# A change to a kernel

A Trainium2 kernel in raw Bass. Each change is traced through the code before it is run; then its result is given, and at the end why.

## The inputs

From the reference program:

~~~python
kernel_name = 'mk_xattn_ffn_d1_seqx_r8_2b48e6'
~~~

The reference program's inputs, by name, type and shape:

~~~text
x: float32 [4, 256, 256]
itok_BxS_13_99985: int32 [4, 256]
ctx_2048: float32 [4, 256, 256]
L0_ffn_gate_w: float32 [8, 256]
L0_ffn_expert_fc1: float32 [8, 176, 256]
L0_ffn_expert_fc2: float32 [8, 176, 256]
L0_ffn_expert_proj: float32 [8, 256, 176]
L0_ffn_shared_fc1: float32 [704, 256]
L0_ffn_shared_fc2: float32 [704, 256]
L0_ffn_shared_proj: float32 [256, 704]
L0_ffn_shared_gate_w: float32 [1, 256]
~~~

## The kernel

This version passes the check below. Parts that the changes do not touch are left out, as marked.

~~~python
from contextlib import ExitStack
import concourse.bass as bass
from concourse import mybir
ALU = mybir.AluOpType
ACT = mybir.ActivationFunctionType
AX = mybir.AxisListType
F32 = mybir.dt.float32
F32R = mybir.dt.float32r
BF16 = mybir.dt.bfloat16
I32 = mybir.dt.int32
U32 = mybir.dt.uint32
P = 128
D = 256
KD = D // P
TOK = 1024
NT = TOK // P
HALF = 512
TH = HALF // P
E1 = 4
F1 = 256
# ... lines 21 to 23 left out
FS = 704
NJ1 = E1 * F1 // P
NJS = -(-FS // P)
R = P // 2
WT = 3 * D
NB = F2 // 2
WU = KD * 2 * F2
# ... lines 31 to 38 stand in the diff
LAG = {"u1": 3, "us": 2}
RING = max(LAG.values()) + 1
# ... lines 41 to 62 stand in the diff
NG1 = 2 * E1
def downs():
# ... lines 65 to 71 stand in the diff
        u = max(u, end)
    return after
DOWNS = downs()
def group_of(u):
    return sum(ends_group(v) for v in range(u))
def first_of_group(u):
# ... lines 78 to 88 stand in the diff
    with ExitStack() as ctx:
        def sb(name, shape, dt):
            return ctx.enter_context(nc.sbuf_tensor(name, shape, dt))
        def sem(name):
            return ctx.enter_context(nc.semaphore(name))
        w_hi = sb("w_hi", [P, E2 * WX], F32R)
        w_lo = sb("w_lo", [P, E2 * WX], F32R)
        W1 = E1 * KD * F1
        w1_hi, w1_lo = [w[:, E2 * WX - W1:].rearrange("p (e k f) -> p e k f", e=E1, k=KD) for w in (w_hi, w_lo)]
        wx_hi, wx_lo = [w[:].rearrange("p (e c) -> p e c", e=E2) for w in (w_hi, w_lo)]
        ws_hi = sb("ws_hi", [P, NJS, WT], F32R)
        ws_lo = sb("ws_lo", [P, NJS, WT], F32R)
        g_raw = sb("g_raw", [P, KD, NG], F32)
        g_hl = sb("g_hl", [P, KD, 2, NG], F32R)
# ... lines 103 to 109 stand in the diff
        eid = sb("eid", [P, NT], F32)
        mask = sb("mask", [P, E1, NT], F32)
        work = sb("work", [P, 4, HALF], F32)
        sg = work[:, 0:2]
# ... lines 114 to 126 stand in the diff
        upper = sb("upper", [P, P], BF16)
        ones = sb("ones", [P, P], BF16)
        ones8 = sb("ones8", [P, E2], F32)
        half_neg = sb("half_neg", [P, TH], F32)
# ... lines 131 to 138 left out
        gs = sb("gs", [P, NT], F32)
        es = sb("es", [P, NT], F32)
        m8 = sb("m8", [P, NT, 8], F32)
        top = sb("top", [P, NT, 2], F32)
# ... lines 143 to 151 stand in the diff
        n_i = sb("n_i", [P, E2], I32)
        n_t = sb("n_t", [P, E2], F32)
# ... lines 154 to 156 left out
        place_f = sb("place_f", [P, 2, NT], F32)
# ... lines 158 to 179 stand in the diff
        g_ok = sem("g_ok")
        ve_ok = sem("ve_ok")
        rstd_ok = sem("rstd_ok")
        xn_ok = sem("xn_ok")
        z_ok = sem("z_ok")
        drained = sem("drained")
# ... lines 186 to 189 left out
        down_ok = sem("down_ok")
        y_free = sem("y_free")
        lg_ok = sem("lg_ok")
        exp_ok = sem("exp_ok")
# ... lines 194 to 201 stand in the diff
        up_ok = sem("up_ok")
# ... lines 203 to 205 left out
        hphi_ok = sem("hphi_ok")
# ... lines 207 to 222 stand in the diff
                raw = raw[:, 0:KD * F1].rearrange("p (k f) -> p k f", k=KD)
                return ctx_t[:, n], raw, w1_hi[:, n], w1_lo[:, n]
            if n < E1 + NJS:
                j = n - E1
# ... lines 227 to 236 stand in the diff
        @block.sync
        def _(sp):
            def load_x(h):
                for q in range(h * TH // 2, (h + 1) * TH // 2):
                    sp.dma_start(xs[:, 2 * q:2 * q + 2], xf[:, 2 * q:2 * q + 2]).then_inc(x_in[q], 16)
            load_x(0)
            for n in range(NSTG):
                if n >= NSTAGE:
                    split_done(sp, n - NSTAGE)
                src, dst, _, _ = stage_views(n)
                sp.dma_start(dst, src).then_inc(stage_in[n % NSTAGE], 16)
                if n == 0:
                    load_x(1)
# ... lines 250 to 275 stand in the diff
            nc.gpsimd.memset(ident[:], 0.0)
# ... lines 277 to 291 stand in the diff
                                    pattern=[[1, P]], channel_multiplier=-1).then_inc(consts, 1)
            def rstds(n):
                t = TH * (n % 2)
                pool.wait_ge(ve_ok, n + 1)
                nc.gpsimd.tensor_tensor(rstd[:, t:t + TH], ve[:, t:t + TH], half_neg[:],
                                        ALU.pow).then_inc(rstd_ok, 1)
            def split_lo(n):
# ... lines 299 to 312 stand in the diff
            split_lo(1)
            for i in range(len(STEPS)):
# ... lines 315 to 331 stand in the diff
                _, raw, hi, _ = stage_views(n)
                if n == LATE:
                    act.wait_ge(down_ok, 2 * NJ1)
                act.wait_ge(stage_in[n % NSTAGE], 16 * (n // NSTAGE + 1))
                nc.scalar.copy(hi, raw).then_inc(whi_ok, 1)
            split_hi(0)
            u = 0
            pending = []
            def split_h(v):
# ... lines 341 to 348 stand in the diff
                    n = t_index(i)
                    cols = slice(h * HALF, (h + 1) * HALF)
                    for k in range(KD):
                        nc.scalar.copy(xt_hi[:, k, cols], s[k][:]).then_inc(thi_ok, 1)
                    if n == 0:
                        split_hi(1)
                elif kind[0] == "u":
                    if u >= 2:
                        act.wait_ge(drained, UNITS[u - 2] + 1)
                    n = P - rows(u).start
# ... lines 359 to 365 stand in the diff
                if i == P_STEP + X1:
                    act.wait_ge(lg_ok, 1)
                    nc.scalar.activation(ee[:], lg[:], ACT.Exp)
                    nc.scalar.activation(top[:], tmp[:], ACT.Exp)
                    nc.scalar.activation(eg[:], logit[:, :, E2], ACT.Exp, scale=-1.0).then_inc(exp_ok, 1)
# ... lines 371 to 385 stand in the diff
                if j >= 2:
                    act.wait_ge(hp_ok, j - 1)
                nc.scalar.activation(sp_[:, j % 2], slot[j % 2][1][:, 0:F2], ACT.Silu).then_inc(sp_ok, 1)
            def hidden_hi(j):
# ... lines 390 to 396 stand in the diff
            rows_hi(1)
            for j in range(NX + 1):
                if j < NX:
                    gate_silu(j)
                if j + 2 < NX:
# ... lines 402 to 407 stand in the diff
            def link(ins):
                links[0] += 1
                ins.then_inc(chain, 1)
                dve.wait_ge(chain, links[0])
            def sums(n, tiles):
                for t in tiles:
                    if n < 2 and t % 2 == 0:
                        dve.wait_ge(x_in[t // 2], 16)
                    last = nc.vector.bn_stats(st[:, t], xs[:, t])
                return last
            def statistics(n, done=0):
                t0 = TH * (n % 2)
                link(sums(n, range(t0 + done, t0 + TH)))
                for t in range(t0, t0 + TH):
                    last = nc.vector.bn_aggr(mv[:, t], st[:, t])
                link(last)
                nc.vector.tensor_scalar(ve[:, t0:t0 + TH], mv[:, t0:t0 + TH, 1], EPS, None,
                                        ALU.add).then_inc(ve_ok, 1)
            def normalize(n):
# ... lines 427 to 429 left out
                for t in range(TH * (n % 2), TH * (n % 2) + TH):
                    nc.vector.tensor_scalar(xn[:, t, 0:D], xs[:, t], mv[:, t, 0:1], rstd[:, t:t + 1],
                                            ALU.subtract, ALU.mult).then_inc(xn_ok, 1)
            def masks():
                dve.wait_ge(ids_in, 16)
                link(nc.vector.tensor_scalar(eid[:], idt[:], float(VOCAB // E1), None, ALU.is_ge))
                for k in (2, 3):
                    link(nc.vector.scalar_tensor_tensor(eid[:], idt[:], float(k * (VOCAB // E1)), eid[:],
                                                        ALU.is_ge, ALU.add))
                for e in range(E1):
                    last = nc.vector.tensor_scalar(mask[:, e], eid[:], float(e), None, ALU.is_equal)
# ... lines 441 to 446 stand in the diff
                t = slice(h * TH, (h + 1) * TH)
                for n in range(h * TH, (h + 1) * TH):
                    last = nc.vector.max(m8[:, n], logit[:, n, 0:E2])
                link(last)
                for n in range(h * TH, (h + 1) * TH):
                    last = nc.vector.max_index(i8[:, n], m8[:, n], logit[:, n, 0:E2])
                link(last)
                link(nc.vector.tensor_copy(i8f[:, t], i8[:, t]))
                for k in range(2):
                    last = nc.vector.tensor_tensor(oh[:, k, t], iota8[:].unsqueeze(1).broadcast_to([P, TH, E2]),
# ... lines 457 to 471 stand in the diff
                                        ALU.subtract).then_inc(lg_ok, 1)
            def shared_gate():
                dve.wait_ge(exp_ok, 1)
# ... lines 475 to 490 stand in the diff
                    dve.wait_ge(y_free, g)
                for t in range(TH):
                    n = h * TH + t
                    y = ybanks[g % 2][t // 2][:, t % 2]
                    weight = mask[:, g % E1, n:n + 1] if g < NG1 else gs[:, n:n + 1]
                    ins = nc.vector.scalar_tensor_tensor(xs[:, n], y, weight, xs[:, n], ALU.mult, ALU.add)
                ins.then_inc(y_free, 1)
            statistics(0)
            sums(1, range(TH, TH + AHEAD))
            normalize(0)
# ... lines 501 to 507 stand in the diff
                    n = t_index(i)
                    cols = slice(h * HALF, (h + 1) * HALF)
                    for k in range(KD):
                        dve.wait_ge(thi_ok, KD * n + k + 1)
                        last = nc.vector.tensor_tensor(xt_lo[:, k, cols], s[k][:],
                                                       xt_hi[:, k, cols].bitcast(F32), ALU.subtract)
                    last.then_inc(drained, 1)
                    if n == 1:
                        masks()
                        dve.wait_ge(ghi_ok, 1)
                        nc.vector.tensor_tensor(g_lo, g_raw[:], g_hi.bitcast(F32),
                                                ALU.subtract).then_inc(g_ok, 1)
                if kind == "r":
# ... lines 521 to 523 left out
                    nc.vector.tensor_reduce(logit[:, h * TH:(h + 1) * TH],
                                            parts.rearrange("p t (s g) -> p t g s", s=2), AX.X,
                                            ALU.add).then_inc(drained, 1)
                    dve.wait_ge(drained, i + 1)
                    choose(h)
                elif kind == "p":
# ... lines 530 to 536 left out
                    nc.vector.tensor_tensor(place_e[:], s[0][:, 0:NT * E2].rearrange("p (t e) -> p t e", e=E2),
                                            start[:].unsqueeze(1).broadcast_to([P, NT, E2]),
                                            ALU.add).then_inc(drained, 1)
                    dve.wait_ge(drained, i + 1)
                    for k in range(2):
# ... lines 542 to 548 stand in the diff
                    if u >= 2:
                        dve.wait_ge(hlo_ok, u - 1)
                    nc.vector.tensor_tensor(hf[rows(u), u % 2], sg[rows(u), u % 2], b[rows(u)],
# ... lines 552 to 559 stand in the diff
                if i == T_STEPS[0]:
                    normalize(1)
                if i == P_STEP + X1:
                    exponents()
                if i == P_STEP + X1 + 1:
                    shared_gate()
                if i == P_STEP + X1 + 2:
                    tile_experts()
# ... lines 568 to 590 stand in the diff
                    dve.wait_ge(ht_ok, j - 1)
                nc.vector.tensor_tensor(hp[:, j % 2], sp_[:, j % 2], slot[j % 2][1][:, F2:2 * F2],
# ... lines 593 to 600 stand in the diff
                    dve.wait_ge(back[j % 3], 16 * (j // 3))
                nc.vector.tensor_copy(yp[:, j % 3], yb[j % 2][:, 0]).then_inc(yp_ok, 1)
            rows_lo(0)
# ... lines 604 to 611 stand in the diff
                if 1 <= j <= NX:
# ... lines 613 to 627 stand in the diff
                return nc.tensor.matmul(ps, lhs, rhs, start=start, stop=stop, skip_group_check=True)
            def down(u):
                kind, h, j = STEPS[UNITS[u]]
                pe.wait_ge(hhi_ok, u + 1)
# ... lines 632 to 637 stand in the diff
                    w_h, w_l = [a[rows(u), j, 2 * D:3 * D] for a in (ws_hi, ws_lo)]
                tiles = [(ybanks[g % 2][t // 2][:, t % 2], slice(t * P, t * P + P)) for t in range(TH)]
                for t, (y, cols) in enumerate(tiles):
                    add(y, h_hi[rows(u), u % RING, cols], w_h, start=first_of_group(u) and t % 2 == 0)
                    add(y, h_hi[rows(u), u % RING, cols], w_l)
                pe.wait_ge(hlo_ok, u + 1)
                for y, cols in tiles:
# ... lines 645 to 665 stand in the diff
                cols = slice(h * HALF, (h + 1) * HALF)
                if kind == "t":
                    n = t_index(i)
                    pe.wait_ge(xn_ok, TH * (n + 1))
                    for k in range(KD):
                        for t in range(TH):
                            last = nc.tensor.transpose(s[k][:, t * P:t * P + P], xn[:, h * TH + t, k * P:k * P + P],
                                                       ident[:])
                elif kind == "r":
                    pe.wait_ge(drained, T_STEPS[2 + h] + 1)
                    pe.wait_ge(g_ok, 1)
                    for t in range(TH):
                        at = h * HALF + t * P
                        for k in range(KD):
# ... lines 680 to 682 left out
                            last = nc.tensor.matmul(s[0][:, t * GW:t * GW + NG], xt_lo[:, k, at:at + P],
                                                    g_hi[:, k], start=False, stop=k == KD - 1,
                                                    skip_group_check=True)
                elif kind == "p":
                    pe.wait_ge(chosen_ok, 2)
                    flat = chosen[:].rearrange("p t e -> p (t e)")
                    nc.tensor.matmul(s[0][:, 0:NT * E2], upper[:], flat, start=True, stop=False, skip_group_check=True)
                    for d in range(1, NT):
                        nc.tensor.matmul(s[0][:, d * E2:NT * E2], ones[:], flat[:, 0:(NT - d) * E2],
# ... lines 692 to 697 stand in the diff
                        split_done(pe, j * P // F1)
                        banks = [[[a[:, j * P // F1, k, (j % 2) * P:(j % 2) * P + P] for a in (w1_hi, w1_lo)]
                                  for k in range(KD)]]
# ... lines 701 to 705 left out
                    for b, w in enumerate(banks):
                        for k in range(KD):
                            pe.wait_ge(thi_ok, KD * n + k + 1)
                            add(s[b][:], w[k][0], xt_hi[:, k, cols], start=k == 0)
                            add(s[b][:], w[k][1], xt_hi[:, k, cols])
                        pe.wait_ge(drained, T_STEPS[n] + 1)
# ... lines 712 to 725 stand in the diff
                    pe.wait_ge(hp_ok, j - 1)
# ... lines 727 to 737 stand in the diff
                if j >= 2:
                    pe.wait_ge(hplo_ok, j - 1)
                else:
                    pe.wait_ge(y_free, NG1 + 2)
                for b in range(2):
                    last = nc.tensor.transpose(slot[j % 2][2][0:NB, b * P:b * P + P], hp[:, j % 2, b * NB:(b + 1) * NB],
                                               ident[:])
                last.then_inc(ht_ok, 1)
            def down_x(j, e):
                pe.wait_ge(hphi_ok, j + 1)
                if j >= 2:
                    pe.wait_ge(yp_ok, j - 1)
                else:
                    pe.wait_ge(y_free, NG1 + 2)
# ... lines 752 to 763 stand in the diff
                if j < NX:
                    expert[j] = nc.tensor.snap(regs[j], min_val=0, max_val=E2 - 1)
                    up(j, expert[j])
                if j + 2 < NX:
                    rows_t(j + 2)
                if 1 <= j <= NX:
# ... lines 770 to 775 stand in the diff
    from concourse import mybir as mb
    from concourse.bass_utils import run_bass_kernel_spmd
    x = np.ascontiguousarray(inputs["x"]).reshape(TOK, D)
    ids = np.ascontiguousarray(inputs["itok_BxS_13_99985"]).reshape(TOK)
    ctx_t = np.ascontiguousarray(np.asarray(inputs["ctx_2048"]).reshape(E1, F1, KD, P).transpose(3, 0, 2, 1))
# ... lines 781 to 811 left out
~~~

## The check

Each version is built for the chip and then run in the instruction-level simulator with its race detector on. The run must end, and the outputs must be finite and agree with the reference within bounds. A version can fail by a data race, a semaphore race, a deadlock, NaN or inf, wrong values, a read of memory that it has not written, or a refusal by the build. The simulator fills memory that was never written with NaN and refuses most reads of bytes that still belong to an earlier tile.

## Change 1, to the kernel above

~~~diff
--- before.py
+++ after.py
@@ -31,8 +31,7 @@
 WD = 2 * D
 WX = WU + WD
 NX = 2 * TOK // P + E2 - 1
-ROW = D + 2
-OOB = 4096.0
+POST = 3
 GW = 32
 NG = 10
 EPS = 1e-5
@@ -41,22 +40,23 @@
 AHEAD = 3
 WARM = 50
 NSTAGE = 3
-CH = 4
-LOADS = [(c, min(CH, NX - c)) for c in range(0, NX, CH)]
-PAIR_LOADS = [(t, 2) for t in range(0, NT - 2, 2)] + [(t, 1) for t in range(NT - 2, NT)]
+RX = 6
+PAIR_LOADS = [(t, 2) for h in (1, 0) for t in range(h * TH, (h + 1) * TH, 2)]
 def schedule():
     h1 = [("u1", 0, j) for j in range(NJ1)], [("u1", 1, j) for j in range(NJ1)]
     sh = [("us", 0, j) for j in range(NJS)], [("us", 1, j) for j in range(NJS)]
     return ([("t", 0, 0)] + h1[0][:2] + [("t", 1, 0)] + h1[0][2:] + h1[1][:6] + [("t", 0, 0)] + h1[1][6:7] + [("r", 0, 0)] + h1[1][7:]
             + sh[0][:1] + sh[0][1:3] + [("t", 1, 0)] + sh[0][3:4] + [("r", 1, 0)] + sh[0][4:5]
-            + [("p", 0, 0)] + sh[0][5:] + sh[1])
+            + [("p", 0, 0)] + sh[0][5:] + sh[1][:1] + [("q", 0, 0)] + sh[1][1:])
 STEPS = schedule()
 UNITS = [i for i, s in enumerate(STEPS) if s[0][0] == "u"]
 T_STEPS = [i for i, s in enumerate(STEPS) if s[0] == "t"]
+E_AT = len(STEPS) - POST
+NPRE = len(UNITS) - POST
 P_STEP = STEPS.index(("p", 0, 0))
 def ends_group(u):
-    kind, _, j = STEPS[UNITS[u]]
-    return j % (F1 // P) == F1 // P - 1 if kind == "u1" else j == NJS - 1
+    kind, h, j = STEPS[UNITS[u]]
+    return j % (F1 // P) == F1 // P - 1 if kind == "u1" else j == NJS - 1 or (h, j) == (1, NJS - 1 - POST)
 def rows(u):
     return slice(R, P) if STEPS[UNITS[u]][0] == "us" and STEPS[UNITS[u]][2] == NJS - 1 else slice(0, P)
 GROUP_END = [u for u in range(len(UNITS)) if ends_group(u)]
@@ -65,7 +65,11 @@
     after, u, lag = [], 0, 0
     for i, (kind, _, _) in enumerate(STEPS):
         lag = LAG.get(kind, lag)
-        end = len(UNITS) if i == len(STEPS) - 1 else sum(s + lag <= i for s in UNITS)
+        end = sum(s + lag <= i for s in UNITS)
+        if i == E_AT - 1:
+            end = NPRE
+        if i == len(STEPS) - 1:
+            end = len(UNITS)
         if i == UNITS[E1 * F1 // P * 2]:
             end = E1 * F1 // P * 2
         after.append(list(range(u, max(u, end))))
@@ -78,11 +82,12 @@
     return u == 0 or ends_group(u - 1)
 def t_index(i):
     return sum(s[0] == "t" for s in STEPS[:i])
-LAST_RING = len(UNITS) - 3
+LAST_RING = NPRE - RING + 1
 NSTG = E1 + NJS + E2
 FIRST = 2
 SPLIT_UNITS = [0, 2, 3, 5, 6, 8, 9, 11, 12, 14, 16, 17, 18, 19, 20, 21]
 X1 = 1
+STORE_AFTER = 12, 14
 SPLITS = {UNITS[u]: FIRST + k for k, u in enumerate(SPLIT_UNITS)}
 NORM_STEP = {n: next(i for i, d in enumerate(DOWNS) if GROUP_END[E1 * (n - 1) - 1] in d) for n in (2, 3)}
 def program(nc, x, ids, ctx_t, ws, wx, gate, out):
@@ -103,7 +108,7 @@
         g_hi, g_lo = g_hl[:, :, 0], g_hl[:, :, 1]
         stage = sb("stage", [P, NSTAGE, WX], F32)
         xs = sb("xs", [P, NT, D], F32)
-        xn = sb("xn", [P, NT, ROW], F32)
+        xn = sb("xn", [P, NT, D], F32)
         xt_hi = sb("xt_hi", [P, KD, TOK], F32R)
         xt_lo = sb("xt_lo", [P, KD, TOK], F32R)
         idt = sb("idt", [P, NT], I32)
@@ -114,13 +119,12 @@
         hf = work[:, 2:4]
         h_hi = sb("h_hi", [P, RING, HALF], F32R)
         h_lo = sb("h_lo", [P, RING, HALF], F32R)
-        xr = sb("xr", [P, 2, CH, ROW], F32)
+        xr = sb("xr", [P, RX, D], F32)
         xp_hi, xp_lo = [a[:, :, 0:D].rearrange("p r (k n) -> p r k n", k=KD) for a in (h_hi, h_lo)]
         hp_hi, hp_lo = [a[0:NB, :, D:2 * D].rearrange("p r (b n) -> p r b n", b=2) for a in (h_hi, h_lo)]
         sp_ = sb("sp_", [P, 2, F2], F32)
         hp = sb("hp", [P, 2, F2], F32)
         yp = sb("yp", [P, 3, D], F32)
-        fill = sb("fill", [P, ROW], F32)
         ident = sb("ident", [P, P], F32)
         iota8 = sb("iota8", [P, E2], F32)
         iota_j = sb("iota_j", [P, NX, E2], F32)
@@ -143,9 +147,6 @@
         i8 = sb("i8", [P, NT, 8], U32)
         i8f = sb("i8f", [P, NT, 8], F32)
         prob = sb("prob", [P, NT, 2], F32)
-        first = sb("first", [P, NT], F32)
-        second = sb("second", [P, NT], F32)
-        wt = sb("wt", [P, NT, 2], F32)
         tmp = sb("tmp", [P, NT, 2], F32)
         oh = sb("oh", [P, 2, NT, E2], F32)
         chosen = sb("chosen", [P, NT, E2], BF16)
@@ -158,22 +159,29 @@
         place = sb("place", [P, 2, NT], I32)
         past = sb("past", [P, NX, E2], F32)
         te = sb("te", [P, NX], F32)
-        te2 = sb("te2", [P, NX], F32)
         te_i = sb("te_i", [P, NX], I32)
+        iota_p = work[:, 0, 0:P]
+        iota_b = sb("iota_b", [P, P], BF16)
+        val = sb("val", [P, 2, NT, 2], F32)
+        place_j = sb("place_j", [P, 2 * NT], F32)
+        place_p = sb("place_p", [P, 2 * NT], F32)
+        at_p = sb("at_p", [P, 2 * NT, P], BF16)
+        at_j = sb("at_j", [P, 2 * NT, NX], BF16)
+        at_v = sb("at_v", [P, 2 * NT, 2, NX], BF16)
+        row_f = sb("row_f", [P, NX], F32)
         row = sb("row", [P, NX], I32)
+        src = sb("src", [P, NX], I32)
         slot = [[ctx.enter_context(nc.psum_tensor(f"slot{i}_{b}", [P, HALF], F32)) for b in range(3)]
                 for i in range(2)]
         yb = [ctx.enter_context(nc.psum_tensor(f"y{b}", [P, 2, D], F32)) for b in range(TH // 2)]
         ybanks = [yb, [slot[i][2][:].rearrange("p (t d) -> p t d", t=2) for i in range(2)]]
-        rows_in = nc.dram_tensor("rows_in", (NX * P, ROW), F32).ap()
+        rows_in = nc.dram_tensor("rows_in", (TOK + 1, D), F32).ap()
         rows_out = nc.dram_tensor("rows_out", (2 * TOK, D), F32).ap()
         x_in = [sem(f"x_in{q}") for q in range(NT // 2)]
         g_in = sem("g_in")
         ids_in = sem("ids_in")
         stage_in = [sem(f"stage_in{i}") for i in range(NSTAGE)]
         consts = sem("consts")
-        fill_ok = sem("fill_ok")
-        filled = sem("filled")
         lo_ok = sem("lo_ok")
         whi_ok = sem("whi_ok")
         ghi_ok = sem("ghi_ok")
@@ -194,8 +202,10 @@
         chosen_ok = sem("chosen_ok")
         place_ok = sem("place_ok")
         tiles_ok = sem("tiles_ok")
+        hot_ok = sem("hot_ok")
+        src_ok = sem("src_ok")
         sent = sem("sent")
-        rows_ok = [sem(f"rows_ok{i}") for i in range(2)]
+        rows_ok = [sem(f"rows_ok{i}") for i in range(RX)]
         xt_ok = sem("xt_ok")
         xhi_ok = sem("xhi_ok")
         xlo_ok = sem("xlo_ok")
@@ -207,16 +217,19 @@
         hplo_ok = sem("hplo_ok")
         yd_ok = sem("yd_ok")
         yp_ok = sem("yp_ok")
-        row_ok = sem("row_ok")
         back = [sem(f"back{i}") for i in range(3)]
         pair_in = [sem(f"pair_in{t}") for t in range(NT)]
         chain = sem("chain")
+        scaled = sem("scaled")
         added = sem("added")
+        sum0_ok = sem("sum0_ok")
         out_ok = sem("out_ok")
         stored = sem("stored")
         xf = x.rearrange("(t p) d -> p t d", p=P)
         of = out.rearrange("(t p) d -> p t d", p=P)
         LATE = NSTG - -(-W1 // WX)
+        def ring(j):
+            return (NPRE + j % 3) % RING
         def stage_views(n):
             raw = stage[:, n % NSTAGE]
             if n < E1:
@@ -227,10 +240,11 @@
                 return ws[j], raw[:, 0:WT], ws_hi[:, j], ws_lo[:, j]
             e = n - E1 - NJS
             return wx[e], raw, wx_hi[:, e], wx_lo[:, e]
-        def pair_buf(q):
+        def pair_buf(t):
+            q = [t0 for t0, _ in PAIR_LOADS].index(t)
             if q < NSTAGE:
                 return stage[:, q, 0:4 * D].rearrange("p (t c) -> p t c", t=2)
-            return xr[:].rearrange("p b j c -> p (b j c)")[:, 0:4 * D].rearrange("p (t c) -> p t c", t=2)
+            return xr[:, 0:4].rearrange("p (t k) c -> p t (k c)", t=2)
         def split_done(eng, n):
             eng.wait_ge(lo_ok, n + 1)
         block = ctx.enter_context(nc.Block())
@@ -250,26 +264,26 @@
                     sp.dma_start(idt[:], ids).then_inc(ids_in, 16)
                 if n == 1:
                     sp.dma_start(g_raw[:], gate).then_inc(g_in, 16)
-                if n == 3:
-                    sp.wait_ge(fill_ok, 2)
-                    sp.dma_start(rows_in.rearrange("(j p) c -> p j c", p=P),
-                                 fill[:].unsqueeze(1).broadcast_to([P, NX, ROW])).then_inc(filled, 16)
-            sp.wait_ge(sent, 16 * 2 * NT)
-            for c, (j0, nj) in enumerate(LOADS):
-                if c >= 2:
-                    sp.wait_ge(xt_ok, LOADS[c - 1][0])
-                    sp.wait_ge(row_ok, LOADS[c - 1][0])
-                sp.dma_start(xr[:, c % 2, 0:nj], rows_in.rearrange("(j p) c -> p j c", p=P)[:, j0:j0 + nj])\
-                    .then_inc(rows_ok[c % 2], 16)
+                for h in range(2):
+                    if n == STORE_AFTER[h]:
+                        sp.wait_ge(xn_ok, (h + 3) * TH)
+                        t = h * TH
+                        sp.dma_start(rows_in[0:TOK].rearrange("(t p) d -> p t d", p=P)[:, t:t + TH],
+                                     xn[:, t:t + TH]).then_inc(sent, 16)
+            sp.dma_start(rows_in[TOK:TOK + 1], xn[0:1, 0]).then_inc(sent, 16)
             for i in range(3):
                 sp.wait_ge(back[i], 16 * len(range(i, NX, 3)))
             pairs = rows_out.rearrange("(t p k) d -> p t (k d)", p=P, k=2)
+            sp.wait_ge(xt_ok, NX)
             for t, n in PAIR_LOADS:
-                sp.dma_start(pair_buf(t // 2)[:, t % 2:t % 2 + n], pairs[:, t:t + n]).then_inc(pair_in[t], 16)
-            for t, n in PAIR_LOADS:
-                sp.wait_ge(out_ok, t + n)
-                sp.dma_start(of[:, t:t + n], xs[:, t:t + n]).then_inc(stored, 16)
-            sp.wait_ge(stored, 16 * len(PAIR_LOADS))
+                sp.dma_start(pair_buf(t), pairs[:, t:t + n]).then_inc(pair_in[t], 16)
+            for t in range(0, TH, 2):
+                sp.wait_ge(sum0_ok, 2 * (t + 2))
+                sp.dma_start(of[:, t:t + 2], xs[:, t:t + 2]).then_inc(stored, 16)
+            for t in range(TH, NT, 2):
+                sp.wait_ge(out_ok, t - TH + 2)
+                sp.dma_start(of[:, t:t + 2], xs[:, t:t + 2]).then_inc(stored, 16)
+            sp.wait_ge(stored, 16 * NT // 2)
         @block.gpsimd
         def _(pool):
             nc.gpsimd.memset(half_neg[:], -0.5)
@@ -277,15 +291,18 @@
             nc.gpsimd.memset(ones8[:], 1.0)
             nc.gpsimd.memset(ones[:], 1.0)
             nc.gpsimd.memset(upper[:], 1.0)
-            nc.gpsimd.memset(fill[:, 0:D], 0.0).then_inc(fill_ok, 1)
-            nc.gpsimd.memset(fill[:, D:ROW], OOB).then_inc(fill_ok, 1)
             nc.gpsimd.iota(iota8[:], pattern=[[1, E2]], base=0, channel_multiplier=0,
                            allow_small_or_imprecise_dtypes=True)
             nc.gpsimd.iota(iota_j[:], pattern=[[1, NX], [0, E2]], base=0, channel_multiplier=0,
                            allow_small_or_imprecise_dtypes=True)
-            nc.gpsimd.iota(xn[:, :, D], pattern=[[2 * P, NT]], base=0, channel_multiplier=2,
+            nc.gpsimd.iota(val[:, :, :, 0], pattern=[[0, 2], [-1, NT]], base=NT, channel_multiplier=0,
+                           allow_small_or_imprecise_dtypes=True)
+            nc.gpsimd.iota(val[:, :, :, 1], pattern=[[1, 2], [0, NT]], base=0, channel_multiplier=2,
+                           allow_small_or_imprecise_dtypes=True)
+            nc.gpsimd.iota(iota_p, pattern=[[1, P]], base=0, channel_multiplier=0,
                            allow_small_or_imprecise_dtypes=True).then_inc(consts, 1)
             pool.wait_ge(consts, 1)
+            nc.gpsimd.tensor_copy(iota_b[:], iota_p)
             nc.gpsimd.affine_select(out=ident[:], in_=ident[:], compare_op=ALU.not_equal, fill=1.0,
                                     base=0, pattern=[[-1, P]], channel_multiplier=1)
             nc.gpsimd.affine_select(out=upper[:], in_=upper[:], compare_op=ALU.is_gt, fill=0.0, base=0,
@@ -299,14 +316,13 @@
                 _, raw, hi, lo = stage_views(n)
                 pool.wait_ge(whi_ok, n + 1)
                 nc.gpsimd.tensor_tensor(lo, raw, hi.bitcast(F32), ALU.subtract).then_inc(lo_ok, 1)
-            def dispatch():
-                pool.wait_ge(place_ok, 1)
-                pool.wait_ge(filled, 16)
-                for t in range(NT):
-                    for k in range(2):
-                        nc.gpsimd.indirect_dma_start(
-                            out=rows_in, out_offset=bass.IndirectOffsetOnAxis(ap=place[:, k, t:t + 1].bitcast(U32), axis=0),
-                            in_=xn[:, t], in_offset=None).then_inc(sent, 16)
+            def gather(j):
+                if j >= RX:
+                    pool.wait_ge(xt_ok, j - RX + 1)
+                nc.gpsimd.indirect_dma_start(
+                    out=xr[:, j % RX], out_offset=None, in_=rows_in,
+                    in_offset=bass.IndirectOffsetOnAxis(ap=src[:, j:j + 1].bitcast(U32), axis=0))\
+                    .then_inc(rows_ok[j % RX], 16)
             rstds(0)
             split_lo(0)
             rstds(1)
@@ -315,17 +331,35 @@
                 for n in (2, 3):
                     if i == NORM_STEP[n]:
                         rstds(n)
-                if i == P_STEP:
-                    dispatch()
                 if i in SPLITS:
                     split_lo(SPLITS[i])
+            pool.wait_ge(src_ok, 1)
+            pool.wait_ge(sent, 16 * 3)
+            for j in range(RX):
+                gather(j)
             for j in range(NX):
                 pool.wait_ge(yp_ok, j + 1)
-                pool.wait_ge(row_ok, j + 1)
                 nc.gpsimd.indirect_dma_start(
                     out=rows_out, out_offset=bass.IndirectOffsetOnAxis(ap=row[:, j:j + 1].bitcast(U32), axis=0),
                     in_=yp[:, j % 3], in_offset=None, bounds_check=2 * TOK - 1, oob_is_err=False)\
                     .then_inc(back[j % 3], 16)
+                if j + RX < NX:
+                    gather(j + RX)
+            pool.wait_ge(y_free, NG1 + 1)
+            n_sum = 0
+            for t0, n in PAIR_LOADS:
+                if t0 < TH:
+                    pool.wait_ge(pair_in[t0], 16)
+                    for t in range(t0, t0 + n):
+                        for k in range(2):
+                            row_k = pair_buf(t0)[:, t % 2, k * D:(k + 1) * D]
+                            nc.gpsimd.tensor_scalar(row_k, row_k, prob[:, t, k:k + 1], None, ALU.mult)\
+                                .then_inc(scaled, 1)
+                            n_sum += 1
+                            pool.wait_ge(scaled, n_sum)
+                            if k:
+                                pool.wait_ge(sum0_ok, n_sum - 1)
+                            nc.gpsimd.tensor_tensor(xs[:, t], row_k, xs[:, t], ALU.add).then_inc(sum0_ok, 1)
         @block.scalar
         def _(act):
             def split_hi(n):
@@ -341,8 +375,13 @@
                 act.wait_ge(drained, UNITS[v] + 1)
                 if v >= RING:
                     act.wait_ge(down_ok, v - RING + 1)
+                if v == NPRE:
+                    act.wait_ge(yd_ok, NX)
+                    act.wait_ge(hplo_ok, NX)
                 nc.scalar.copy(h_hi[rows(v), v % RING], hf[rows(v), v % 2]).then_inc(hhi_ok, 1)
-            for i, (kind, h, j) in enumerate(STEPS):
+            def step(i):
+                nonlocal u
+                kind, h, j = STEPS[i]
                 s = slot[i % 2]
                 act.wait_ge(z_ok, i + 1)
                 if kind == "t":
@@ -359,7 +398,7 @@
                     nc.scalar.activation(sg[rows(u), u % 2], s[0][0:n], ACT.Silu).then_inc(silu_ok, 1)
                     pending.append(u)
                     u += 1
-                if len(pending) > 1 or (pending and kind in "trp"):
+                if len(pending) > 1 or (pending and kind in "trpq"):
                     split_h(pending.pop(0))
                 if i in SPLITS:
                     split_hi(SPLITS[i])
@@ -371,15 +410,18 @@
                 if i == T_STEPS[1]:
                     act.wait_ge(g_in, 16)
                     nc.scalar.copy(g_hi, g_raw[:]).then_inc(ghi_ok, 1)
+            for i in range(E_AT):
+                step(i)
             for v in pending:
                 split_h(v)
+            pending.clear()
             def rows_hi(j):
                 act.wait_ge(xt_ok, j + 1)
                 if j >= 3:
                     act.wait_ge(up_ok, j - 2)
                 if j == 2:
-                    act.wait_ge(down_ok, len(UNITS) - 1)
-                nc.scalar.copy(xp_hi[:, j % 3], slot[j % 2][0][:, 0:D].rearrange("p (k n) -> p k n", k=KD))\
+                    act.wait_ge(down_ok, LAST_RING + 2)
+                nc.scalar.copy(xp_hi[:, ring(j)], slot[j % 2][0][:, 0:D].rearrange("p (k n) -> p k n", k=KD))\
                     .then_inc(xhi_ok, 1)
             def gate_silu(j):
                 act.wait_ge(up_ok, j + 1)
@@ -390,7 +432,7 @@
                 act.wait_ge(ht_ok, j + 1)
                 if j >= 3:
                     act.wait_ge(yd_ok, j - 2)
-                nc.scalar.copy(hp_hi[:, j % 3], slot[j % 2][2][0:NB, 0:D].rearrange("p (b n) -> p b n", b=2))\
+                nc.scalar.copy(hp_hi[:, ring(j)], slot[j % 2][2][0:NB, 0:D].rearrange("p (b n) -> p b n", b=2))\
                     .then_inc(hphi_ok, 1)
             act.wait_ge(down_ok, LAST_RING + 1)
             rows_hi(0)
@@ -402,6 +444,10 @@
                     rows_hi(j + 2)
                 if j:
                     hidden_hi(j - 1)
+            for i in range(E_AT, len(STEPS)):
+                step(i)
+            for v in pending:
+                split_h(v)
         @block.vector
         def _(dve):
             links = [0]
@@ -441,6 +487,8 @@
                 link(last)
             def split_h(v):
                 dve.wait_ge(hhi_ok, v + 1)
+                if v == NPRE:
+                    dve.wait_ge(yd_ok, NX)
                 nc.vector.tensor_tensor(h_lo[rows(v), v % RING], hf[rows(v), v % 2], h_hi[rows(v), v % RING].bitcast(F32),
                                         ALU.subtract).then_inc(hlo_ok, 1)
             def choose(h):
@@ -457,15 +505,26 @@
                                                    i8f[:, t, k:k + 1].broadcast_to([P, TH, E2]), ALU.is_equal)
                 link(last)
                 nc.vector.tensor_tensor(chosen[:, t], oh[:, 0, t], oh[:, 1, t], ALU.add).then_inc(chosen_ok, 1)
-                link(nc.vector.tensor_tensor(xn[:, t, D + 1], i8f[:, t, 0], i8f[:, t, 1], ALU.add))
+                dve.wait_ge(chosen_ok, h + 1)
             def tile_experts():
                 link(nc.vector.tensor_tensor(past[:], end_t[:].unsqueeze(1).broadcast_to([P, NX, E2]), iota_j[:],
                                              ALU.is_le))
                 link(nc.vector.tensor_reduce(te[:], past[:], AX.X, ALU.add))
                 link(nc.vector.tensor_scalar(te[:], te[:], float(E2 - 1), None, ALU.min))
-                nc.vector.tensor_scalar(te2[:], te[:], 2.0, None, ALU.mult)
                 nc.vector.tensor_copy(te_i[:], te[:]).then_inc(tiles_ok, 1)
                 dve.wait_ge(tiles_ok, 1)
+            def hot_rows():
+                for q in range(2 * NT):
+                    last = nc.vector.tensor_scalar(at_p[:, q], iota_b[:], place_p[:, q:q + 1], None, ALU.is_equal)
+                last.then_inc(hot_ok, 1)
+            def hot_tiles():
+                link(nc.vector.tensor_tensor(at_j[:], iota_j[:, :, 0].unsqueeze(1).broadcast_to([P, 2 * NT, NX]),
+                                             place_j[:].unsqueeze(2).broadcast_to([P, 2 * NT, NX]), ALU.is_equal))
+                v = val[:].rearrange("p k t v -> p (k t) v")
+                for n in range(2):
+                    last = nc.vector.tensor_tensor(at_v[:, :, n], at_j[:],
+                                                   v[:, :, n:n + 1].broadcast_to([P, 2 * NT, NX]), ALU.mult)
+                last.then_inc(hot_ok, 1)
             def exponents():
                 nc.vector.tensor_tensor(tmp[:], m8[:, :, 0:2], m8[:, :, 0:1].broadcast_to([P, NT, 2]), ALU.subtract)
                 nc.vector.tensor_tensor(lg[:], logit[:, :, 0:E2], m8[:, :, 0:1].broadcast_to([P, NT, E2]),
@@ -475,16 +534,9 @@
                 link(nc.vector.tensor_scalar(gs[:], eg[:], 1.0, None, ALU.add))
                 link(nc.vector.reciprocal(gs[:], gs[:]))
             def probabilities():
-                nc.vector.tensor_tensor(first[:], i8f[:, :, 0], i8f[:, :, 1], ALU.is_lt)
                 link(nc.vector.tensor_reduce(es[:], ee[:], AX.X, ALU.add))
-                nc.vector.reciprocal(es[:], es[:])
-                link(nc.vector.tensor_scalar(second[:], first[:], -1.0, 1.0, ALU.mult, ALU.add))
+                link(nc.vector.reciprocal(es[:], es[:]))
                 link(nc.vector.tensor_tensor(prob[:], top[:], es[:].unsqueeze(2).broadcast_to([P, NT, 2]), ALU.mult))
-                for k in range(2):
-                    nc.vector.tensor_tensor(wt[:, :, k], prob[:, :, k], first[:], ALU.mult)
-                    last = nc.vector.tensor_tensor(tmp[:, :, k], prob[:, :, 1 - k], second[:], ALU.mult)
-                link(last)
-                link(nc.vector.tensor_tensor(wt[:], wt[:], tmp[:], ALU.add))
             def drain_y(g, h):
                 dve.wait_ge(down_ok, GROUP_END[g] + 1)
                 if g:
@@ -501,7 +553,9 @@
             statistics(1, AHEAD)
             u = 0
             pending = []
-            for i, (kind, h, j) in enumerate(STEPS):
+            def step(i):
+                nonlocal u
+                kind, h, j = STEPS[i]
                 s = slot[i % 2]
                 dve.wait_ge(z_ok, i + 1)
                 if kind == "t":
@@ -542,7 +596,17 @@
                         last = nc.vector.tensor_tensor(oh[:, k], oh[:, k], place_e[:], ALU.mult)
                     link(last)
                     link(nc.vector.tensor_reduce(place_f[:], oh[:], AX.X, ALU.add))
-                    nc.vector.tensor_copy(place[:], place_f[:]).then_inc(place_ok, 1)
+                    link(nc.vector.tensor_copy(place[:], place_f[:]))
+                    link(nc.vector.tensor_scalar(place[:], place[:], P.bit_length() - 1, None, ALU.arith_shift_right))
+                    flat = [a[:].rearrange("p k t -> p (k t)") for a in (place, place_f)]
+                    link(nc.vector.tensor_copy(place_j[:], flat[0]))
+                    link(nc.vector.scalar_tensor_tensor(place_p[:], place_j[:], -float(P), flat[1], ALU.mult, ALU.add))
+                elif kind == "q":
+                    link(nc.vector.tensor_scalar(row_f[:], s[0][:, 0:NX], -2.0 * P, 2.0 * TOK, ALU.mult, ALU.add))
+                    nc.vector.tensor_tensor(row_f[:], row_f[:], s[0][:, NX:2 * NX], ALU.add).then_inc(drained, 1)
+                    dve.wait_ge(drained, i + 1)
+                    link(nc.vector.tensor_copy(row[:], row_f[:]))
+                    nc.vector.tensor_scalar(src[:], row[:], 1, None, ALU.arith_shift_right).then_inc(src_ok, 1)
                 elif kind[0] == "u":
                     dve.wait_ge(silu_ok, u + 1)
                     b = s[0] if kind == "u1" or j == NJS - 1 else s[1]
@@ -552,8 +616,12 @@
                                             ALU.mult).then_inc(drained, 1)
                     pending.append(u)
                     u += 1
-                if len(pending) > 1 or (pending and kind in "tp"):
+                if len(pending) > 1 or (pending and kind in "tpq"):
                     split_h(pending.pop(0))
+                if i == P_STEP:
+                    hot_rows()
+                if i == P_STEP + 1:
+                    hot_tiles()
                 for n in (2, 3):
                     if i == NORM_STEP[n] + 1:
                         normalize(n)
@@ -568,23 +636,20 @@
                 if i == P_STEP + X1 + 3:
                     probabilities()
                 for g, end in enumerate(GROUP_END):
-                    if end in DOWNS[i] and i < len(STEPS) - 1:
+                    if end in DOWNS[i] and i not in (E_AT - 1, len(STEPS) - 1):
                         drain_y(g, STEPS[UNITS[end]][1])
                         if g in (E1 - 1, NG1 - 1):
                             dve.wait_ge(y_free, g + 1)
                             statistics(2 + g // E1)
+            for i in range(E_AT):
+                step(i)
             for v in pending:
                 split_h(v)
+            pending.clear()
             def rows_lo(j):
                 dve.wait_ge(xhi_ok, j + 1)
-                nc.vector.tensor_tensor(xp_lo[:, j % 3], slot[j % 2][0][:, 0:D].rearrange("p (k n) -> p k n", k=KD),
-                                        xp_hi[:, j % 3].bitcast(F32), ALU.subtract).then_inc(xlo_ok, 1)
-            def row_numbers(j):
-                c = j // CH
-                dve.wait_ge(rows_ok[c % 2], 16 * (c // 2 + 1))
-                tail = xr[:, c % 2, j % CH, D:ROW]
-                nc.vector.scalar_tensor_tensor(row[:, j:j + 1], tail[:, 1:2], te2[:, j:j + 1], tail[:, 0:1],
-                                               ALU.is_lt, ALU.add).then_inc(row_ok, 1)
+                nc.vector.tensor_tensor(xp_lo[:, ring(j)], slot[j % 2][0][:, 0:D].rearrange("p (k n) -> p k n", k=KD),
+                                        xp_hi[:, ring(j)].bitcast(F32), ALU.subtract).then_inc(xlo_ok, 1)
             def hidden(j):
                 dve.wait_ge(sp_ok, j + 1)
                 if j >= 2:
@@ -593,8 +658,8 @@
                                         ALU.mult).then_inc(hp_ok, 1)
             def hidden_lo(j):
                 dve.wait_ge(hphi_ok, j + 1)
-                nc.vector.tensor_tensor(hp_lo[:, j % 3], slot[j % 2][2][0:NB, 0:D].rearrange("p (b n) -> p b n", b=2),
-                                        hp_hi[:, j % 3].bitcast(F32), ALU.subtract).then_inc(hplo_ok, 1)
+                nc.vector.tensor_tensor(hp_lo[:, ring(j)], slot[j % 2][2][0:NB, 0:D].rearrange("p (b n) -> p b n", b=2),
+                                        hp_hi[:, ring(j)].bitcast(F32), ALU.subtract).then_inc(hplo_ok, 1)
             def result(j):
                 dve.wait_ge(yd_ok, j + 1)
                 if j >= 3:
@@ -604,8 +669,9 @@
             rows_lo(1)
             drain_y(NG1 + 1, 1)
             for j in range(NX + 2):
+                if j == NX + 1:
+                    step(E_AT)
                 if j < NX:
-                    row_numbers(j)
                     hidden(j)
                 if j + 2 < NX:
                     rows_lo(j + 2)
@@ -613,15 +679,27 @@
                     hidden_lo(j - 1)
                 if j >= 2:
                     result(j - 2)
-            for t0, n in PAIR_LOADS:
+            def add_pairs(t0):
                 dve.wait_ge(pair_in[t0], 16)
                 for k in range(2):
-                    for t in range(t0, t0 + n):
+                    for t in range(t0, t0 + 2):
                         if k:
-                            dve.wait_ge(added, t + 1)
-                        pair = pair_buf(t // 2)[:, t % 2].rearrange("p (k d) -> p k d", k=2)
-                        nc.vector.scalar_tensor_tensor(xs[:, t], pair[:, k], wt[:, t, k:k + 1], xs[:, t], ALU.mult,
-                                                       ALU.add).then_inc(out_ok if k else added, 1)
+                            dve.wait_ge(added, (t0 - TH) * 2 + t % 2 + 1)
+                        nc.vector.scalar_tensor_tensor(xs[:, t], pair_buf(t0)[:, t % 2, k * D:(k + 1) * D],
+                                                       prob[:, t, k:k + 1], xs[:, t], ALU.mult,
+                                                       ALU.add).then_inc(added, 1)
+            for i in range(E_AT + 1, len(STEPS)):
+                step(i)
+            for v in pending:
+                split_h(v)
+            for t in range(TH, NT, 2):
+                add_pairs(t)
+            dve.wait_ge(down_ok, len(UNITS))
+            dve.wait_ge(added, 2 * TH)
+            g = NG1 + 2
+            for t in range(TH):
+                nc.vector.scalar_tensor_tensor(xs[:, TH + t], ybanks[g % 2][t // 2][:, t % 2], gs[:, TH + t:TH + t + 1],
+                                               xs[:, TH + t], ALU.mult, ALU.add).then_inc(out_ok, 1)
         @block.tensor
         def _(pe):
             def add(ps, lhs, rhs, start=False, stop=False):
@@ -632,6 +710,8 @@
                 g = group_of(u)
                 if first_of_group(u) and g >= 2:
                     pe.wait_ge(y_free, g - 1)
+                if u == NPRE:
+                    pe.wait_ge(yp_ok, NX)
                 if kind == "u1":
                     w_h, w_l = [a[:, j * P // F1, j % KD, :] for a in (w1_hi, w1_lo)]
                 else:
@@ -645,21 +725,21 @@
                     last = add(y, h_lo[rows(u), u % RING, cols], w_h, stop=ends_group(u))
                 last.then_inc(down_ok, 1)
             def rows_t(j):
-                c = j // CH
-                pe.wait_ge(rows_ok[c % 2], 16 * (c // 2 + 1))
+                pe.wait_ge(rows_ok[j % RX], 16 * (j // RX + 1))
                 if j < 2:
-                    pe.wait_ge(drained, len(STEPS) - j % 2)
+                    pe.wait_ge(drained, E_AT - j % 2)
                 else:
                     pe.wait_ge(xlo_ok, j - 1)
                 for k in range(KD):
                     last = nc.tensor.transpose(slot[j % 2][0][:, k * P:k * P + P],
-                                               xr[:, c % 2, j % CH, k * P:k * P + P], ident[:])
+                                               xr[:, j % RX, k * P:k * P + P], ident[:])
                 last.then_inc(xt_ok, 1)
             pe.wait_ge(consts, 2)
             for _ in range(WARM):
                 nc.tensor.matmul(slot[1][2][:, 0:P], ones[:], upper[:], start=True, stop=True)
             regs = [pe.alloc_register(f"expert{j}") for j in range(NX)]
-            for i, (kind, h, j) in enumerate(STEPS):
+            def step(i):
+                kind, h, j = STEPS[i]
                 s = slot[i % 2]
                 if i >= 2:
                     pe.wait_ge(drained, i - 1)
@@ -692,6 +772,12 @@
                                          start=False, stop=d == NT - 1, skip_group_check=True)
                     for t in range(NT):
                         last = nc.tensor.matmul(s[1][:, 0:E2], ones[:], chosen[:, t], start=t == 0, stop=t == NT - 1)
+                elif kind == "q":
+                    pe.wait_ge(hot_ok, 2)
+                    for q in range(2 * NT):
+                        last = nc.tensor.matmul(s[0][:, 0:2 * NX], at_p[:, q],
+                                                at_v[:, q].rearrange("p v j -> p (v j)"),
+                                                start=q == 0, stop=q == 2 * NT - 1)
                 else:
                     if kind == "u1":
                         n = h
@@ -712,14 +798,14 @@
                         for k in range(KD):
                             last = add(s[b][:], w[k][0], xt_lo[:, k, cols], stop=k == KD - 1)
                 last.then_inc(z_ok, 1)
-                if i == len(STEPS) - 1:
+                if i == E_AT - 1:
                     pe.wait_ge(tiles_ok, 1)
                     nc.tensor.load(regs, te_i[0:1, 0:NX])
                 for u in DOWNS[i]:
-                    down(u)
-                    if i == len(STEPS) - 1 and u == LAST_RING:
+                    if i == E_AT - 1 and u == LAST_RING + 1:
                         rows_t(0)
                         rows_t(1)
+                    down(u)
             def up(j, e):
                 pe.wait_ge(xhi_ok, j + 1)
                 if j >= 2:
@@ -727,11 +813,11 @@
                 z = slot[j % 2][1][:, 0:2 * F2]
                 cols = [bass.ds(e * WX + k * 2 * F2, 2 * F2) for k in range(KD)]
                 for k in range(KD):
-                    add(z, xp_hi[:, j % 3, k], w_hi[:, cols[k]], start=k == 0)
-                    add(z, xp_hi[:, j % 3, k], w_lo[:, cols[k]])
+                    add(z, xp_hi[:, ring(j), k], w_hi[:, cols[k]], start=k == 0)
+                    add(z, xp_hi[:, ring(j), k], w_lo[:, cols[k]])
                 pe.wait_ge(xlo_ok, j + 1)
                 for k in range(KD):
-                    last = add(z, xp_lo[:, j % 3, k], w_hi[:, cols[k]], stop=k == KD - 1)
+                    last = add(z, xp_lo[:, ring(j), k], w_hi[:, cols[k]], stop=k == KD - 1)
                 last.then_inc(up_ok, 1)
             def hidden_t(j):
                 pe.wait_ge(hp_ok, j + 1)
@@ -752,12 +838,14 @@
                 y = yb[j % 2][:, 0]
                 cols = [bass.ds(e * WX + WU + b * D, D) for b in range(2)]
                 for b in range(2):
-                    add(y, hp_hi[:, j % 3, b], w_hi[0:NB, cols[b]], start=b == 0)
-                    add(y, hp_hi[:, j % 3, b], w_lo[0:NB, cols[b]])
+                    add(y, hp_hi[:, ring(j), b], w_hi[0:NB, cols[b]], start=b == 0)
+                    add(y, hp_hi[:, ring(j), b], w_lo[0:NB, cols[b]])
                 pe.wait_ge(hplo_ok, j + 1)
                 for b in range(2):
-                    last = add(y, hp_lo[:, j % 3, b], w_hi[0:NB, cols[b]], stop=b == 1)
+                    last = add(y, hp_lo[:, ring(j), b], w_hi[0:NB, cols[b]], stop=b == 1)
                 last.then_inc(yd_ok, 1)
+            for i in range(E_AT):
+                step(i)
             split_done(pe, NSTG - 1)
             expert = {}
             for j in range(NX + 2):
@@ -770,6 +858,10 @@
                     hidden_t(j - 1)
                 if j >= 2:
                     down_x(j - 2, expert[j - 2])
+                if j == NX:
+                    step(E_AT)
+            for i in range(E_AT + 1, len(STEPS)):
+                step(i)
 def kernel(**inputs):
     import numpy as np
     import concourse.bacc as bacc
~~~

### Trace

1. Hunks in order.
 - Constants: `POST`, `RX`, `PAIR_LOADS`, a new `q` step, `E_AT`, `NPRE`, and a split of the last shared group.
 - `downs`, `LAST_RING`, `STORE_AFTER`.
 - Buffers: `xn` and `xr` lose their tail columns; `fill`, `first`, `second`, `wt`, `te2` go; `iota_b`, `val`, `place_j`, `place_p`, `at_p`, `at_j`, `at_v`, `row_f`, `src` come. `iota_p` aliases `work`. `rows_in` becomes TOK+1 rows.
 - Semaphores `hot_ok`, `src_ok`, `scaled`, `sum0_ok`; six `rows_ok`; `ring(j)`, `pair_buf`.
 - Sync: the fill goes, `xn` is stored, the tail is reordered. Pool: new iotas, gathers replace the scatter, first-half sums.
 - Scalar, Vector, Tensor: loops become `step(i)`; three steps run after the experts.

2. Schedule by hand. NJ1=8, NJS=6. Steps: 0 t, 1-2 u0-u1, 3 t, 4-15 u2-u13, 16 t, 17 u14, 18 r, 19 u15, 20-22 u16-u18, 23 t, 24 u19, 25 r, 26 u20, 27 p, 28 u21, 29 u22, 30 q, 31-35 u23-u27. So E_AT=33, NPRE=25 and `UNITS[25]`=33. Group ends at the tail are u21 (g 8), u24 (g 9), u27 (g 10). `DOWNS[30]` is [21], `DOWNS[31]` [22], `DOWNS[32]` [23,24], 33 and 34 are empty, `DOWNS[35]` [25,26,27]. LAST_RING=22, so `u == LAST_RING + 1` (23) does occur at step 32.

3. Can the Sync waits stall the weight loads? At n=12 it waits `xn_ok` 12, which normalize(2) gives at step 13 (`NORM_STEP[2]`=12). Stage 13 is split at u17. At n=14 it waits 16, from normalize(3) at step 21; stage 15 is first needed at u19, step 24. Neither wait depends on a later load. The padding row is stored third, and Pool waits `sent` 48, the full total.

4. Removed waits. The `filled`/`fill_ok` block goes with its DMA. `sent` moves to Pool ahead of the gathers. The removed `link` in `choose` becomes `dve.wait_ge(chosen_ok, h + 1)`. `row_ok` becomes `src_ok`: `row` is written with `link`, then `src` increments, and Pool reads both after that.

5. Does `iota_p` in `work[:, 0]` clash with `sg`? The iota raises `consts` to 1, Pool waits, copies to `iota_b`, and the later `consts` increment follows that copy on the same Pool queue. Tensor waits `consts` 2 before step 0, and Scalar writes `sg` only after `z_ok`. The second increment completes only when all cores finish it, and each core takes instructions in order, so the copy has finished. Each element stays on its own partition.

6. Index arithmetic. `val` v=0 is 8-t, v=1 is 2p+k, at most 255, exact in bf16. The place is split by a shift of 7 into `place_j`, and `place_p` = place - 128*place_j. The q matmul contracts tokens: lhsT `at_p[:, q]` is [128,128], rhs is [128,46] with NX=23, one bank. A hit gives 2048-256(8-t)+2p+k = 256t+2p+k; a miss gives 2048. `src` is then the token, or 1024, the extra stored row, so no index leaves `rows_in`; row 2048 fails `bounds_check` 2047 and is skipped. All 2048 result rows are written once. Only one PSUM input appears in each Vector instruction.

7. `hot_ok` reaches 2 at Vector step 28; q is Tensor step 30. q increments `drained` once, keeping the step count exact. `place_j` and `at_j` are linked before their readers.

8. Gather ring. gather(6) waits `xt_ok` 1, gather(22) waits 17: the transpose out of that slot is done. `rows_ok[j % 6]` counts 16 per round, with one DMA in flight per semaphore.

9. Are the h buffers still live? ring gives slots 1,2,3 for j%3=0,1,2. Slot 0 holds u24. rows_hi(0) waits `down_ok` 23, freeing slots 1 (u21) and 2 (u22). rows_hi(2) takes slot 3 (u23) and waits 24. On return, split_h(25) waits `yd_ok` 23 and `hplo_ok` 23 on Scalar, `yd_ok` 23 on Vector; u26 and u27 follow on those queues. `rows_lo` precedes `hidden_lo` on Vector, so its reads of `xp_hi` are covered as well.

10. Banks of the late steps. Step 33 uses slot[1][0] and [1], last held by j=21; step 34 uses slot[0], last held by j=22. up(22) waited `xlo_ok` 23 and hidden_t(22) waited `hp_ok` 23, which needs the gate_silu reads. Both precede step 33 on Tensor. down(25) writes `yb` after `yp_ok` 23, so every result has been copied; its `start` clears each bank afresh.

11. Cycle at the tail? At j=23 Tensor runs hidden_t(22), down_x(21), step 33. Vector does hidden_lo(22) and result(21), then step 33 at j=24, then result(22). Scalar's hidden_hi(22) needs only `ht_ok` 23. down_x(22) needs `hplo_ok` 23, already given at Vector j=23. Step 35 waits `drained` 34, from Vector step 33. No cycle appears. `drain_y` skips i=32 and 35; group 9 is drained explicitly, and group 10 at the end.

12. Pair sums. PAIR_LOADS order is 4,6,0,2: three stage slots, then `xr[:, 0:4]`, guarded by `xt_ok` 23. The stage readers end by `lo_ok` 18, which Tensor waits in `split_done(pe, NSTG - 1)` before the experts, and Sync waits `xt_ok` 23, which Tensor gives after that. Pool waits `y_free` 9, after drain_y(8, 0), the last Vector write of tiles 0-3. For t=0: n_sum 1, then 2 waiting `sum0_ok` 1; Sync waits 4 and 8. Vector: t0=4 waits `added` 1,2 and t0=6 waits 5,6; the final adds wait 8 and `down_ok` 28. `out_ok` 2 and 4, `stored` 64 for four stores. `prob[:, t, k]` now matches k because rows carry 2·token+k, so the old swap is rightly absent.

13. Does `xs[:, 4:8]` from drain_y(9) reach add_pairs ordered? Tensor waits `y_free` 10 in hidden_t(0), and that returns through `ht_ok` and `hphi_ok` to Vector.

14. Space grows by about 3.5 KiB per partition (`at_p` 4096, `at_v` 1472, `at_j` 736 and small ones, less about 3.4 KiB). F2 and some buffers are left out, so no total can be formed.

15. No fault is found. The riskiest new access is the reuse of the h ring after the experts, closed by `act.wait_ge(yd_ok, NX)` with `act.wait_ge(hplo_ok, NX)`. The forecast is that the version runs to the end and agrees; the unseen space total is the residual doubt.

Verdict before the run: it passes the check (chance of passing: 82 in 100).

### Result

The version passed the check.

## Why change 1 passed

A near version deadlocked:

~~~text
DeadlockException: Deadlock detected!
simulate(): machine quiescent with 10 timeline(s) still parked — deadlock:
  Core 0: ACT waits for PE, PE waits for ACT.
  Core 0: ACT is stuck at I-593 (TensorCopy, kernel.py:427): xt_ok (Sem139) is 0 and must be >= 1. PE I-2419 (Matmult, kernel.py:744) would add 1, but comes 12 instructions after I-3871, where PE is stuck; 20 more instructions would add to it.
  Core 0: PE is stuck at I-3871 (FusedRegOps, just before kernel.py:716): xhi_ok (Sem140) is 0 and must be >= 1. ACT I-593 (TensorCopy, kernel.py:427) would add 1, but ACT is stuck at it; 22 more instructions would add to it.
[cut]
~~~

From that version to this one (the hunks that bear on the fault; 4 others are left out):

~~~diff
--- before.py
+++ after.py
@@ -813,8 +803,8 @@
                     nc.tensor.load(regs, te_i[0:1, 0:NX])
                 for u in DOWNS[i]:
-                    down(u)
-                    if i == E_AT - 1 and u == LAST_RING:
+                    if i == E_AT - 1 and u == LAST_RING + 1:
                         rows_t(0)
                         rows_t(1)
+                    down(u)
             def up(j, e):
                 pe.wait_ge(xhi_ok, j + 1)
~~~

The fragile place is where the first two expert transposes are issued. By `downs`, `DOWNS[31]` is [22] and the last step before the experts, `E_AT - 1` = 32, gets [23, 24]. `LAST_RING` = `NPRE - RING + 1` = 25 - 4 + 1 = 22. The near version tested `u == LAST_RING` while `i == E_AT - 1`; unit 22 is not in that list, so `rows_t(0)` and `rows_t(1)` were never issued.

The message shows this. ACT sits in `rows_hi(0)` with `xt_ok` 0, needing 1. PE sits in `up(0)` with `xhi_ok` 0. The next PE increment of `xt_ok`, I-2419, comes 12 instructions behind the stuck I-3871, with 20 more after it: 21 in all, which is `rows_t(2)` to `rows_t(22)`, not 23.

The passing line `u == LAST_RING + 1` meets unit 23 in step 32, so both transposes go out, now before `down(u)`. Their `drained` waits, 33 and 32, need only Vector steps 32 and 31, whose matmuls PE has already issued; their `rows_ok` waits need gathers 0 and 1, which Pool issues after `src_ok` from Vector step 30 and `sent` 48. `rows_hi(0)` waits `down_ok` 23, given by units 0 to 22; `rows_hi(2)` waits 24, which `down(23)` gives right after the transposes. The deciding rule comes from the code: a wait needs an increment that its producer reaches.

On a chip. No chip run of this version is shown, and a pass in the simulator leaves that open.

The trace in hindsight. The forecast was right. Step 2 decided it: it worked out `DOWNS[31]` as [22] and `DOWNS[32]` as [23,24] and checked that unit 23 occurs at step 32, which is exactly where the near version failed. Step 9 added the matching `down_ok` 23 and 24. One clause is inexact: step 11 says that `hidden_hi(22)` needs only `ht_ok` 23, but the code also waits `yd_ok` 20 there; that is harmless, since `down_x(19)` precedes `hidden_t(22)` on Tensor. The space doubt in step 14 is settled as far as the build goes, since the version was built and ran; its terms come to 7000 bytes added less 3428, about 3.5 KiB. Steps 3, 11 and 12, on stalls at the stores and the tail, are borne out by a run that ended.

To carry over. When a schedule is re-cut and an action is triggered by a unit number inside one step's list, compute that list and confirm that the number is in it. A trigger that never fires leaves its semaphore short and deadlocks the waiters.
